# A change to a kernel

A Trainium2 kernel in raw Bass. Each change is traced through the code before it is run; then its result is given, and at the end why.

## The inputs

From the reference program:

~~~python
kernel_name = 'mk_seq_postln_d1_jaxref_r8_516b1a'
~~~

The reference program's inputs, by name, type and shape:

~~~text
L0_attn_X: float32 [8, 512, 128]
L0_attn_W_in: float32 [644, 128]
L0_attn_conv_w: float32 [384, 4]
L0_attn_conv_b: float32 [384]
L0_attn_dt_bias: float32 [4]
L0_attn_A_log: float32 [4]
L0_attn_D: float32 [4]
L0_attn_norm_w: float32 [256]
L0_attn_W_out: float32 [128, 256]
L0_ffn_w_qkv: float32 [128, 384]
L0_ffn_w_o: float32 [128, 128]
L0_ffn_g1: float32 [128]
L0_ffn_b1: float32 [128]
L0_ffn_wg: float32 [128, 8]
L0_ffn_w1: float32 [8, 128, 512]
L0_ffn_bb1: float32 [8, 512]
L0_ffn_w2: float32 [8, 512, 128]
L0_ffn_bb2: float32 [8, 128]
L0_ffn_g2: float32 [128]
L0_ffn_b2: float32 [128]
~~~

## The kernel

This version passes the check below. Parts that the changes do not touch are left out, as marked.

~~~python
import numpy as np
import concourse.bass as bass
from concourse import mybir
from contextlib import ExitStack
F32 = mybir.dt.float32
BF16 = mybir.dt.bfloat16
U32 = mybir.dt.uint32
ALU = mybir.AluOpType
ACT = mybir.ActivationFunctionType
AX = mybir.AxisListType
P = 128
BATCH, SEQ, D = 8, 512, 128
TILES = SEQ // P
EPS = 1e-5
DI, NS, MH, HD, TAPS = 256, 64, 4, 64, 4
# ... lines 16 to 18 left out
class Row:
    def __init__(self, it, p):
        self.it, self.p = it, p
    def __call__(self, per, k):
        return self.it * (2 * per) + (self.p * per + k)
# ... lines 24 to 39 left out
        self.row, self.n = row, 0
# ... lines 41 to 51 left out
def mamba_layer(nc, X, W_in, conv_w, conv_b, dt_bias, A_log, Dskip, norm_w, W_out, x1_dram):
    sems = []
    with ExitStack() as ctx:
        def sb(name, shape, dt=F32):
            return ctx.enter_context(nc.sbuf_tensor(name, shape, dt))
# ... lines 57 to 74 left out
        after = sb("after", [P, P])
# ... lines 76 to 114 left out
        ps = ctx.enter_context(nc.psum_tensor("psA", [P, 8, 512], F32))
        def bank(k, n=1):
            return ps[:, k:k + n, :].rearrange("p k n -> p (k n)")
# ... lines 118 to 365 left out
        def _(dve):
# ... lines 367 to 453 left out
            def states(row):
# ... lines 455 to 460 left out
                for c in range(1, TILES - 1):
# ... lines 462 to 466 left out
                    src = bank(2)[0:NS, DI:2 * DI] if c == 1 else bank(3)[0:NS, 0:DI]
                    nc.vector.tensor_tensor(hs[0:NS, c + 1, :], hs[0:NS, c + 1, :], src, ALU.add).then_inc(h_ready, 1)
# ... lines 469 to 701 left out
BASE = [0, E * REGION[0] + P]
# ... lines 703 to 711 left out
BIAS = D + FC
AH, DH = 16, 8
# ... lines 714 to 716 left out
GROUPS = AH // 4
VW = 32
def qkv_projection(nc, x1_dram, w_qkv, q_parts, k_parts, v_dram):
    sems = []
    with ExitStack() as ctx:
        def sb(name, shape, dt=F32):
            return ctx.enter_context(nc.sbuf_tensor(name, shape, dt))
# ... lines 724 to 737 left out
        ps = ctx.enter_context(nc.psum_tensor("psB0", [P, 8, 512], F32))
# ... lines 739 to 779 left out
        def _(act):
            def xT_copy(it, p):
# ... lines 782 to 785 left out
                nc.scalar.activation(xT[q][:, :], ps[:, 4 * q, :], ACT.Copy).then_inc(xT_sb, 1)
            def body(it, p, first, last):
# ... lines 788 to 791 left out
                for n, name in enumerate("qk"):
                    act.wait_ge(proj_ps, row(3, n + 1))
                    nc.scalar.activation(part[name][q][:, 0, :], ps[:, 4 * q + 1 + n, :], ACT.Copy,
                                         scale=SCALE[name]).then_inc(first_part, 1)
                act.wait_ge(proj_ps, row(3, 3))
                nc.scalar.activation(v[q][:, :, :].rearrange("p t n -> p (t n)"), ps[:, 4 * q + 3, :], ACT.Copy).then_inc(v_sb, 1)
# ... lines 798 to 803 left out
        def _(dve):
# ... lines 805 to 807 left out
            for it in range(0, BATCH // 2):
                for p in range(2):
                    row = Row(it, p)
                    dve.wait_ge(third_part, it * 4)
                    for n, name in enumerate("qk"):
                        dve.wait_ge(first_part, row(2, n + 1))
                        nc.vector.scalar_tensor_tensor(out=rest[name][p][:, :], in0=ps[:, 4 * p + 1 + n, :], scalar=SCALE[name],
# ... lines 815 to 820 left out
        def _(pe):
# ... lines 822 to 824 left out
            def turn(it, p):
# ... lines 826 to 829 left out
                for t in range(TILES):
                    ins = nc.tensor.transpose(ps[:, 4 * q, t * P:(t + 1) * P], x1[q][:, t, :], ident[:, :])
                ins.then_inc(xT_ps, 1)
            def body(it, p, first, last):
# ... lines 834 to 840 left out
                for n in range(2):
                    nc.tensor.matmul(ps[:, 4 * q + 1 + n, :], wqk[:, n, :, :].rearrange("p d h -> p (d h)"), xT[q][:, :],
                                     start=True, stop=True).then_inc(proj_ps, 1)
                for t in range(TILES):
                    ins = nc.tensor.matmul(ps[:, 4 * q + 3, t * P:(t + 1) * P], xT[q][:, t * P:(t + 1) * P],
# ... lines 846 to 850 left out
MAX_UNITS = [(qt, 4 * g + h, n) for g in range(GROUPS) for qt, n in ((0, 4), (1, 2), (2, 1), (3, 1)) for h in range(0, 4, n)]
EXP_UNITS = [(g, kt, h, n) for g in range(GROUPS) for kt, n in ((0, 1), (1, 1), (2, 2), (3, 4)) for h in range(0, 4, n)]
NMAX, NEXP, STEPS = len(MAX_UNITS), len(EXP_UNITS), GROUPS * TILES
EXP_COUNT = NEXP + 1
# ... lines 855 to 857 left out
PLACES = [("copy last pv", 0, 5), ("last heads", GROUPS - 1, 6), ("last divide", GROUPS - 1, 7), ("out", 0, 8), ("copy out", 0, 9),
          ("spread v", 0, 10), ("wo", 0, 10), ("residual", 0, 11), ("rstd", 0, 12), ("normalise", 0, 14), ("gain", 0, 15),
          ("copy pv", 0, 16), ("heads", 0, 17), ("divide", 0, 18), ("turn h", 0, 20), ("copy h", 0, 21), ("logits", 0, 22),
          ("copy pv", 1, 27), ("heads", 1, 28), ("divide", 1, 29), ("gate", 0, 31), ("ranks", 0, 32),
          ("max rows", 0, 38), ("copy pv", 2, 38), ("split max", 0, 39), ("heads", 2, 41), ("divide", 2, 42)]
# ... lines 863 to 871 left out
TAIL = {"copy last pv": 1, "last heads": 1, "last divide": 2, "out": 2, "copy out": 3, "wo": 3, "residual": 4, "rstd": 4, "normalise": 5,
# ... lines 873 to 881 left out
def schedule(b):
    out, done = [], 0
    last_unit = {g * TILES + kt: u for u, (g, kt, _, _) in enumerate(EXP_UNITS)}
    for slot in range(NEXP):
        out.append(("exp", slot))
        upto = min(NMAX, (slot + 1) * NMAX // MAX_DONE_AT)
        out += [("max", u) for u in range(done, upto)]
        done = upto
        out += [("last pv", s) for s, u in last_unit.items() if u + PV_LAG == slot + NEXP]
# ... lines 891 to 894 left out
        out += [("late scatter", i) for i, at in enumerate(SCATTER_AT) if at == slot + NEXP]
# ... lines 896 to 900 left out
    assert done == NMAX
    return out
def after():
    out = []
    for beat in range(AFTER_BEAT, max(NORM_AT) + 10):
# ... lines 906 to 908 left out
        out += [("late scatter", i) for i, k in enumerate(SCATTER_AT) if k == at + NEXP]
        if at == 0:
            out += [("last pv", g * TILES + kt) for u, (g, kt, h, n) in enumerate(EXP_UNITS) if h + n == 4 and u + PV_LAG >= NEXP]
        out += [(what, GROUPS - 1 if what in ("last heads", "last divide") else 0) for what, k in TAIL.items() if k == at]
# ... lines 913 to 922 left out
def exps_done(row, u):
    return row(EXP_COUNT, EXP_COUNT if u == NEXP - 1 else 0 if u == -1 else u + 1 if u >= 0 else u)
def repeated(ap, n):
    return bass.AP(tensor=ap.tensor, offset=ap.offset, ap=[[0, n]] + [list(x) for x in ap.ap])
def attention_and_experts(nc, x1_dram, q_parts, k_parts, v_dram, w_o, g1, b1, wg, w1, bb1, w2, bb2, g2, b2, slots, results, out):
    sems = []
    with ExitStack() as ctx:
        def sb(name, shape, dt=F32):
            return ctx.enter_context(nc.sbuf_tensor(name, shape, dt))
# ... lines 932 to 964 left out
        rstd = sb("rstd_c", [P, TILES])
        wgs = sb("wgs", [P, E])
        before16, ones16 = sb("before16", [P, P], BF16), sb("ones16", [P, P], BF16)
        rank = sb("rank", [P, E])
        count = pair("count", [P, E])
        rows_of = sb("rows_of", [P, TOPK, ALL_TILES])
        fill_at, fill_idx = pair("fill_at", [P, E]), pair("fill_idx", [P, E], U32)
        filler, nowhere = sb("filler", [P, PAY]), sb("nowhere", [P, 1])
        pay = [pair(f"pay{k}_", [P, TILES, PAY]) for k in range(TOPK)]
        hT = sb("hT_r", [P, SEQ])
        lg, lg2, key = sb("lg", [P, TILES, E]), sb("lg2", [P, TILES, E]), sb("key", [P, TILES, E])
        m = [sb(f"m{k}", [P, TILES, 1]) for k in range(TOPK)]
        kmax = sb("kmax", [P, TILES, 1])
        sel = sb("sel", [P, TOPK, TILES, E])
        cnt = sb("cnt", [P, TILES + 1, E], BF16)
        ex, den = sb("ex", [P, TILES]), sb("den_r", [P, TILES])
        pos = sb("pos", [P, TILES, E])
        pick = sb("pick", [P, TOPK, TILES, E])
        idx = pair("idx", [P, TOPK, TILES], U32)
        J, M = max(PART_TILES), [TILES * rows for rows in PART_ROWS]
        full, passed = [sb(f"full{g}", [1, E, M[g]]) for g in range(2)], sb("passed", [1, E, max(M)])
        table = sb("table", [1, 4, JOBS], U32)
        need, upto = sb("need", [1, E, 1]), sb("upto_p", [1, E + 1])
        number, ids = sb("number", [1, J]), sb("ids", [1, E])
        cmp = sb("cmp", [1, J, E])
        whose, begin, live, slot = sb("whose", [1, J, 1]), sb("begin", [1, J, 1]), sb("live", [1, J, 1]), sb("slot", [1, J, 1])
        h_all = sb("h_all", [P, ALL_TILES, D])
        w2s = sb("w2s", [P, E * F])
        biases = sb("biases", [P, E, BIAS])
        b2b, g2b = sb("b2b", [P, D]), sb("g2b", [P, D])
        hin = [sb(f"hin{k}", [P, PAY]) for k in range(RING)]
        y = [sb(f"y_e{k}", [P, D]) for k in range(RING)]
        hTe = pair("hT_e", [P, P])
        def over(at, end, *what):
            made = []
            for name, shape in what:
                made.append(nc.alloc_sbuf_tensor_at(name, shape, F32, offset=at))
                at += 4 * int(np.prod(shape[1:]))
            assert at <= end, (at, end)
            return made
        w1t = over(first_qk, first_qk + 8192, *[(f"w1t{k}", [P, F]) for k in range(4)])
        pre = over(first_qk + 8192, first_qk + 12288, *[(f"pre{k}", [P, FC, P]) for k in range(2)])
        gT = over(first_qk + 12288, first_qk + 16384, *[(f"gT{k}", [P, FC, P]) for k in range(2)])
        ys = over(first_qk + 16384, first_qk + 24576, *[(f"ys{k}", [P, TOPK, TILES, D]) for k in range(2)])
        x1r = over(first_qk + 24576, past_qk, *[(f"x1r{k}", [P, TILES, D]) for k in range(2)])
        s0, s1, n1, n2, rl, o = [over(second_qk + 4096 * k, first_qk, *[(f"{n}{q}_l", [P, TILES, D]) for q in range(2)])
                                 for k, n in enumerate(("s0", "s1", "n1", "n2", "r", "o"))]
# ... lines 1012 to 1018 stand in the diff
        def y_bank(j):
# ... lines 1020 to 1026 stand in the diff
        s_ps, mx_ready = sem("s_ps"), sem("mx_ready")
        mxT_ps, mpart_ready, mrows = sem("mxT_ps"), sem("mpart_ready"), [sem(f"mrows{p}") for p in range(2)]
        e_ps, exp_ready, masked, pv_ps = sem("e_ps"), sem("exp_ready"), sem("masked"), sem("pv_ps")
        oT_sb, oTt_ps, otok_ready = sem("oT_sb"), sem("oTt_ps"), sem("otok_ready")
        oT2_ps, oT2_sb, o_ps, x1r_loaded = sem("oT2_ps"), sem("oT2_sb"), sem("att_o_ps"), sem("x1r_loaded")
        r_ready, var_ready, rstd_ready, nrm_ready = sem("att_r"), sem("att_var"), sem("att_rstd"), sem("att_nrm")
        gain_done, h_ready = sem("gain_done"), sem("att_h_ready")
        wg_loaded, moe_loaded, route_consts = sem("wg_loaded"), sem("moe_loaded_early"), sem("route_constants")
        hT_ps, hT_sb, lg_ps, ids_ready = sem("hT_ps"), sem("hT_sb"), sem("lg_ps"), sem("ids_ready")
        chosen, gate_exp, pos_ps = sem("chosen"), sem("gate_exp"), sem("pos_ps")
        copied = [sem(f"copied{p}") for p in range(2)]
        scattered = [sem(f"scattered{b}") for b in range(BATCH)]
        planned, filled, dead_filled = [sem(f"planned{g}") for g in range(2)], [sem(f"filled{g}") for g in range(2)], sem("dead_filled")
        dve_own = sem("dve_own_c")
        biases_loaded = sem("moe_biases")
        h_loaded, stored = [sem(f"slots_loaded{k}") for k in range(RING)], [sem(f"results_stored{k}") for k in range(RING)]
        w1_loaded = [sem(f"w1_loaded{k}") for k in range(4)]
        ehT_ps, ehT_sb, up_ps, pre_ready, g_ready = sem("ehT_ps"), sem("ehT_sb"), sem("up_ps"), sem("pre_ready"), sem("g_ready")
        y_ps, y_ready, gated = sem("y_ps"), sem("ey_ready"), sem("gated")
        moe_in, x1_in, out_stored = [[sem(f"{n}{p}") for p in range(2)] for n in ("moe_loaded", "x1_in", "out_stored")]
        half_sum, sum_ready, x1_shifted = sem("moe_half_sum"), sem("moe_sum"), sem("x1_shifted")
        stats_ready, lvar_ready = [sem(f"lstats{k}") for k in range(2)], [sem(f"lvar_ready{k}") for k in range(2)]
        eps_added, lrstd_ready = [sem(f"leps{k}") for k in range(2)], [sem(f"lrstd_ready{k}") for k in range(2)]
        shift_ready = [sem(f"lshift{k}") for k in range(2)]
        n1_ready, gain_ready, lr_ready, o_ready = sem("ln1_ready"), sem("lgain_ready"), sem("lr_ready"), sem("o_ready")
        pool_passed, dve_passed, pe_passed = sem("pool_passed_c"), sem("dve_passed_c"), sem("pe_passed_c")
# ... lines 1053 to 1058 stand in the diff
        def offset(eng, row, j, bound):
            return eng.value_load(table[0:1, row, j:j + 1], min_val=0, max_val=bound)
        def part(b):
            return 0 if b < SPLIT else 1
        def times(it, p):
            return it + p // 2 + 1
        def row_tiles(it, p):
            return bass.ds(it * (2 * TILES) + p * TILES, TILES)
        QK_LOADS = 2 * PARTS * 16
        def load_group(sp, it, p, g):
            q, src, heads = p % 2, it * 2 + p, slice(4 * g, 4 * g + 4)
            for s in range(PARTS):
                at = s * PARTS * DH
                sp.dma_start(qx[q][at:at + PARTS * DH, heads, :],
                             q_parts[src].rearrange("j (d h) n -> (j d) h n", d=DH)[:, heads, :]).then_inc(qk_loaded[q][g], 16)
                k = k_parts[src, s].rearrange("(d h) n -> d h n", d=DH)[:, heads, :]
                sp.dma_start(kx[q][at:at + PARTS * DH, heads, :], repeated(k, PARTS)).then_inc(qk_loaded[q][g], 16)
        def load_v(sp, it, p):
            sp.dma_start(vtok[p % 2][:, :, :], v_rows[it * 2 + p]).then_inc(v_loaded[p % 2], 16)
        def store_max(sp, it, p):
            row, q = Row(it, p), p % 2
            sp.wait_ge(mpart_ready, row(4, 4))
            for s in range(PARTS):
                sp.dma_start(qx[q][QK_ROWS + s:QK_ROWS + s + 1, :, :].rearrange("p h (t n) -> p (h t) n", n=P),
                             mparts[:, s, :]).then_inc(mrows[q], 16)
        def copy_h(sp, it, p):
            q = p % 2
            sp.wait_ge(h_ready, Row(it, p)(1, 1))
            sp.dma_start(pay[0][q][:, :, 0:D], pay[1][q][:, :, 0:D]).then_inc(copied[q], 16)
            sp.dma_start(h_all[:, row_tiles(it, p), :], pay[1][q][:, :, 0:D]).then_inc(copied[q], 16)
        @block.sync
        def _(sp):
            for g in range(GROUPS):
                load_group(sp, 0, 0, g)
            load_v(sp, 0, 0)
            sp.dma_start(wo[:, :], w_o).then_inc(w_loaded, 16)
            sp.dma_start(g1b[:, :], over_partitions(g1)).then_inc(w_loaded, 16)
            sp.dma_start(b1b[:, :], over_partitions(b1)).then_inc(w_loaded, 16)
            sp.dma_start(wgs[:, :], wg).then_inc(wg_loaded, 16)
            sp.wait_ge(kones_made, 1)
            for q in range(2):
                sp.dma_start(kx[q][QK_ROWS:MAX_ROWS, :, :], kones[:, :].unsqueeze(1).broadcast_to([PARTS, AH, SEQ])).then_inc(kones_loaded, 16)
            for g in range(GROUPS):
                load_group(sp, 0, 1, g)
            load_v(sp, 0, 1)
            store_max(sp, 0, 0)
            def body(it, p, first, loads, last):
# ... lines 1106 to 1112 left out
                for g in range(GROUPS):
                    if g == GROUPS - 1 and not last:
                        store_max(sp, it, p + 1)
                    if loads:
                        sp.wait_ge(e_ps, row(NEXP, (g + 1) * NEXP // GROUPS))
# ... lines 1118 to 1160 left out
            def load_norm(b):
                q = b % 2
                if b in (0, SPLIT):
# ... lines 1164 to 1166 left out
                    if b == 0:
                        sp.wait_ge(e_ps, BATCH * NEXP)
# ... lines 1169 to 1177 left out
            sp.wait_ge(e_ps, (BATCH - 1) * NEXP)
# ... lines 1179 to 1199 left out
        def _(pool):
# ... lines 1201 to 1287 left out
                pool.wait_ge(eps_added[k], b + 1)
                nc.gpsimd.tensor_tensor(lrs[k][q][:, :], lrs[k][q][:, :], minus_half[:, :], ALU.pow).then_inc(lrstd_ready[k], 1)
            def gain2(b):
                q = b % 2
                if b >= 2:
                    wait_apart(pool, lr_ready, b - 1, pool_passed)
                pool.wait_ge(n1_ready, b + 1)
                nc.gpsimd.tensor_tensor(n2[q][:, :, :], n1[q][:, :, :], g2b[:, :].unsqueeze(1).broadcast_to([P, TILES, D]),
                                        ALU.mult).then_inc(gain_ready, 1)
            def body(it, p, first, last, items):
                row = Row(it, p)
                for what, n in items:
                    if what == "exp":
                        g, kt, h0, heads = EXP_UNITS[n]
                        if h0 + heads == 4:
                            step = g * TILES + kt
                            wait_apart(pool, exp_ready, exps_done(row, n), pool_passed)
                            nc.gpsimd.affine_select(out=pb[step % PBUF][:, :, 0:P], in_=pb[step % PBUF][:, :, 0:P],
                                                    compare_op=ALU.is_ge, fill=0.0, base=0,
                                                    pattern=[[0, 4], [1, P]], channel_multiplier=-1).then_inc(masked, 1)
                    elif what == "spread v" and not last:
                        if not first:
                            pool.wait_ge(pv_ps, row(STEPS, 0))
                        spread_v(pool, it, p + 1)
                    elif what == "rstd" and not first:
                        norm(it, p - 1)
                    elif what == "gain" and not first:
                        gain(it, p - 1)
                    elif what == "scatter" and not first:
                        scatter(it, p - 1, n)
                    elif what == "late scatter" and it * 2 + p >= 2:
                        scatter((it * 2 + p - 2) // 2, p % 2, n)
                    elif what == "fill":
                        fill(part(it * 2 + p - 1 if it * 2 + p == BATCH else 0), n)
                    elif what == "beat" and 0 <= n - 2 < JOBS:
                        store_result(n - 2)
                    elif what == "shift x1":
                        shift_x1(n)
                    elif what == "rstd 1":
                        last_rstd(n, 0)
                    elif what == "gain 2":
                        gain2(n)
                    elif what == "rstd 2":
                        last_rstd(n, 1)
            all_items(pool, body)
        @block.scalar
        def _(act):
# ... lines 1335 to 1341 stand in the diff
                    act.wait_ge(pv_ps, used)
                nc.scalar.activation(pb[step % PBUF][:, h0:h0 + heads, 0:width], src, ACT.Exp).then_inc(exp_ready, 2 if u == NEXP - 1 else 1)
            def oT_copy(row, g):
                act.wait_ge(pv_ps, row(STEPS, TILES * g + TILES))
                act.wait_ge(oTt_ps, row(GROUPS, g))
                nc.scalar.activation(oT[:, :], ps[:, PV_BANK, :], ACT.Copy).then_inc(oT_sb, 1)
            def oT2_copy(row):
                act.wait_ge(oT2_ps, row(1, 1))
                act.wait_ge(o_ps, row(1, 0))
                nc.scalar.activation(oT2[:, :], ps[:, MISC, :], ACT.Copy).then_inc(oT2_sb, 1)
            def hT_copy(it, p):
                row, q = Row(it, p), p % 2
                act.wait_ge(hT_ps, row(1, 1))
                act.wait_ge(lg_ps, row(1, 0))
                nc.scalar.activation(hT[:, :], ps[:, MISC, :], ACT.Copy).then_inc(hT_sb, 1)
                act.wait_ge(h_ready, row(1, 1))
                for k in range(TOPK):
                    nc.scalar.activation(pay[k][q][:, :, D:D + 1].bitcast(U32).rearrange("p t a -> p (t a)"), rows_of[:, k, row_tiles(it, p)],
                                         ACT.Copy).then_inc(ids_ready, 1)
            def gate(row):
                act.wait_ge(chosen, row(CHAIN, DIFFERENCE))
                nc.scalar.activation(ex[:, :], den[:, :], ACT.Exp).then_inc(gate_exp, 1)
            def turned(j):
                act.wait_ge(ehT_ps, j + 1)
                wait(act, up_ps, j - 1)
                nc.scalar.activation(hTe[j % 2][:, :], ps[:, ht_bank(j), 0:P], ACT.Copy).then_inc(ehT_sb, 1)
            def gelu(j):
                act.wait_ge(pre_ready, j + 1)
                wait(act, y_ps, j - 1)
                nc.scalar.activation(gT[j % 2][:, :, :], pre[j % 2][:, :, :], ACT.Gelu_apprx_tanh).then_inc(g_ready, 1)
            def gate_result(j):
                act.wait_ge(y_ready, j + 1)
                nc.scalar.activation(y[j % RING][:, :], y[j % RING][:, :], ACT.Copy, scale=hin[j % RING][:, D + 1:D + 2]).then_inc(gated, 1)
            def first_norm(b):
                q = b % 2
                act.wait_ge(shift_ready[0], b + 1)
                wait(act, gain_ready, b - 1)
                for t in range(TILES):
                    ins = nc.scalar.activation(n1[q][:, t, :], s1[q][:, t, :], ACT.Identity, bias=shift[0][q][:, t:t + 1],
                                               scale=lrs[0][q][:, t:t + 1])
                ins.then_inc(n1_ready, 1)
            def second_norm(b):
                q = b % 2
                act.wait_ge(shift_ready[1], b + 1)
                wait(act, out_stored[q], 16 * (b // 2))
                for t in range(TILES):
                    ins = nc.scalar.activation(o[q][:, t, :], rl[q][:, t, :], ACT.Identity, bias=shift[1][q][:, t:t + 1],
                                               scale=lrs[1][q][:, t:t + 1])
                ins.then_inc(o_ready, 1)
            act.wait_ge(route_consts, CONSTS)
            def body(it, p, first, last, items):
                row, before = Row(it, p), Row(it, p - 1)
                for what, n in items:
                    if what == "exp":
                        exp_unit(row, n)
                    elif what == "copy pv":
                        oT_copy(row, n)
                    elif what == "copy last pv" and not first:
                        oT_copy(before, GROUPS - 1)
                    elif what == "copy out" and not first:
                        oT2_copy(before)
                    elif what == "copy h" and not first:
                        hT_copy(it, p - 1)
                    elif what == "gate" and not first:
                        gate(before)
                    elif what == "beat":
                        if 0 <= n + 2 < JOBS:
                            turned(n + 2)
                        if 0 <= n + 1 < JOBS:
                            gelu(n + 1)
                        if 0 <= n - 1 < JOBS:
                            gate_result(n - 1)
                    elif what == "norm 1":
                        first_norm(n)
                    elif what == "norm 2":
                        second_norm(n)
            all_items(act, body)
        @block.vector
        def _(dve):
            nc.vector.memset(kones[:, :], 1.0).then_inc(kones_made, 1)
            for q in range(2):
                nc.vector.memset(vx[q][:, :, :, :], 0.0).then_inc(vx_made, 1)
            dve.wait_ge(vx_made, 2)
            for q in range(2):
                nc.vector.memset(vx[q][:, :, :, DH:DH + 1], 1.0).then_inc(vx_made, 1)
            def max_unit(row, u, banks=S_BANKS):
                qt, h0, heads = MAX_UNITS[u]
# ... lines 1429 to 1435 stand in the diff
                src = ps[0:TILES * AH, MISC, 0:P]
                dve.wait_ge(mxT_ps, row(1, 1))
                if not (isinstance(it, int) and times(it, p - 1) <= 0):
                    dve.wait_ge(mrows[1 - q], times(it, p - 1) * 16 * PARTS)
                nc.vector.tensor_scalar(mparts[:, 0, :], src, -1.0, None, ALU.mult).then_inc(mpart_ready, 1)
                dve.wait_ge(mpart_ready, row(4, 1))
                nc.vector.scalar_tensor_tensor(out=mrest[:, :], in0=src, scalar=-1.0, in1=mparts[:, 0, :],
                                               op0=ALU.mult, op1=ALU.subtract).then_inc(mpart_ready, 1)
                dve.wait_ge(mpart_ready, row(4, 2))
                nc.vector.tensor_copy(mparts[:, 1, :], mrest[:, :]).then_inc(mpart_ready, 1)
                dve.wait_ge(mpart_ready, row(4, 3))
                nc.vector.tensor_tensor(mparts[:, 2, :], mrest[:, :], mparts[:, 1, :], ALU.subtract).then_inc(mpart_ready, 1)
            def heads(row, g):
                src = ps[:, MISC, :].rearrange("p (t r n) -> p t r n", t=TILES, r=4)
                dve.wait_ge(oTt_ps, row(GROUPS, g + 1))
                dve.wait_ge(otok_ready, row(2 * GROUPS, 2 * g))
                nc.vector.reciprocal(rc[:, :, :, :], src[:, :, :, DH:DH + 1]).then_inc(otok_ready, 1)
                dve.wait_ge(otok_ready, row(2 * GROUPS, 2 * g + 1))
                if g == 0:
                    dve.wait_ge(oT2_ps, row(1, 0))
                nc.vector.tensor_tensor(otok[:, :, g * 32:(g + 1) * 32].rearrange("p t (r d) -> p t r d", r=4),
                                        src[:, :, :, 0:DH], rc[:, :, :, :].broadcast_to([P, TILES, 4, DH]),
                                        ALU.mult).then_inc(otok_ready, 1)
            def residual(row):
                dve.wait_ge(o_ps, row(1, 1))
                dve.wait_ge(x1r_loaded, row(16, 16))
                nc.vector.tensor_tensor(r[:, :, :].rearrange("p t n -> p (t n)"), ps[:, MISC, :],
                                        r[:, :, :].rearrange("p t n -> p (t n)"), ALU.add).then_inc(r_ready, 1)
                dve.wait_ge(r_ready, row(1, 1))
                for t in range(TILES):
                    ins = nc.vector.bn_stats(bst[:, t, :], r[:, t, :])
                ins.then_inc(dve_own, 1)
                dve.wait_ge(rstd_ready, row(2, 0))
                wait_apart(dve, dve_own, row(1, 1), dve_passed)
                for t in range(TILES):
                    ins = nc.vector.bn_aggr(mv[:, t, :], bst[:, t, :])
                ins.then_inc(var_ready, 1)
            def normalise(row):
                dve.wait_ge(var_ready, row(1, 1))
                dve.wait_ge(rstd_ready, row(2, 2))
                for t in range(TILES):
                    ins = nc.vector.tensor_scalar(r[:, t, :], r[:, t, :], mv[:, t, 0:1], rstd[:, t:t + 1],
                                                  ALU.subtract, ALU.mult)
                ins.then_inc(nrm_ready, 1)
            def choose(it, p, i):
                row, q = Row(it, p), p % 2
                v = nc.vector
# ... lines 1483 to 1485 left out
                if i == 0:
                    dve.wait_ge(lg_ps, row(1, 1))
                    ins = v.tensor_copy(lg[:, :, :].rearrange("p t e -> p (t e)"), ps[:, MISC, 0:TILES * E])
# ... lines 1489 to 1509 left out
                elif i == 14:
                    dve.wait_ge(pos_ps, row(1, 1))
                    ins = v.tensor_tensor(pos[:, :, :], ps[:, MISC, 0:TILES * E].rearrange("p (t e) -> p t e", e=E),
                                          by_tile(count[part(it * 2 + p)][:, :].unsqueeze(1)), ALU.add)
                elif i == 15:
                    ends = count[part(it * 2 + p)]
                    ins = v.tensor_tensor(ends[:, :], ps[:, MISC, TILES * E:(TILES + 1) * E], ends[:, :], ALU.add)
# ... lines 1517 to 1534 left out
            def plan(g, i):
# ... lines 1536 to 1577 left out
                else:
                    row, src, number_, op = {21: (0, slot, BASE[g], ALU.add), 23: (1, whose, BIAS, ALU.mult),
                                             24: (2, whose, F, ALU.mult), 25: (3, whose, P, ALU.mult)}[i]
                    ins = v.tensor_scalar(table[:, row, FIRST_TILE[g]:FIRST_TILE[g] + n], src[:, 0:n, 0], float(number_), None, op)
# ... lines 1582 to 1588 left out
            def bias(j):
# ... lines 1590 to 1594 left out
                nc.vector.tensor_tensor(pre[j % 2][:, :, :], ps[:, UP_BANK + j % 2, :].rearrange("p (c n) -> p c n", c=FC),
                                        flat[:, bass.ds(at + D, FC)].unsqueeze(2).broadcast_to([P, FC, P]),
                                        ALU.add).then_inc(pre_ready, 1)
            def result(j):
# ... lines 1599 to 1601 left out
                nc.vector.tensor_tensor(y[j % RING][:, :], ps[:, y_bank(j), 0:D], flat[:, bass.ds(at, D)],
# ... lines 1603 to 1639 left out
            for u in range(NMAX):
                max_unit(Row(0, 0), u, FIRST_BANKS)
            max_rows(Row(0, 0), 0, 0)
            def body(it, p, first, last, items):
                row, before, after = Row(it, p), Row(it, p - 1), Row(it, p + 1)
                for what, n in items:
                    if what == "max" and not last:
                        max_unit(after, n)
                    elif what == "split max" and not last:
                        max_rows(after, it, p + 1)
                    elif what == "divide":
                        heads(row, n)
                    elif what == "last divide" and not first:
                        heads(before, n)
                    elif what == "residual" and not first:
                        residual(before)
                    elif what == "normalise" and not first:
                        normalise(before)
                    elif what == "choose" and not first:
                        choose(it, p - 1, n)
                    elif what == "plan":
                        plan(1 if it * 2 + p == BATCH else 0, n)
                    elif what == "beat":
                        if 0 <= n + 1 < JOBS:
                            bias(n + 1)
                        if 0 <= n < JOBS:
                            result(n)
                        if 0 <= n + 2 < JOBS:
                            find_bias(n + 2)
                    elif what == "sum 1":
                        moe_sum(n)
                    elif what == "sum 2":
                        moe_sum2(n)
                    elif what == "moments 1":
                        moments1(n)
                    elif what == "shift 1":
                        norm_shift(n, 0)
                    elif what == "residual 2":
                        last_residual(n)
                    elif what == "moments 2":
                        moments2(n)
                    elif what == "shift 2":
                        norm_shift(n, 1)
            dve.wait_ge(route_consts, CONSTS)
            all_items(dve, body)
        @block.tensor
        def _(pe):
            pe.wait_ge(consts, 6)
            def max_unit(row, it, p, u, banks=S_BANKS):
                qt, h0, heads = MAX_UNITS[u]
                q, width = p % 2, (qt + 1) * P
                if u % (NMAX // GROUPS) == 0:
                    pe.wait_ge(qk_loaded[q][h0 // 4], times(it, p) * QK_LOADS)
                n = row(NMAX, u + 1 - banks)
# ... lines 1694 to 1700 stand in the diff
                ins.then_inc(s_ps, 1)
            def max_rows(row):
                wait_apart(pe, mx_ready, row(NMAX, NMAX), pe_passed)
                nc.tensor.transpose(ps[0:TILES * AH, MISC, 0:P], mx[:, :, :].rearrange("p h t -> p (h t)"),
                                    ident[:, :]).then_inc(mxT_ps, 1)
            def exp_unit(row, it, p, u):
                g, kt, h0, heads = EXP_UNITS[u]
                q, width = p % 2, SEQ - kt * P
                if u == 0:
                    pe.wait_ge(mrows[q], times(it, p) * 16 * PARTS)
                free = exps_done(row, u - E_BANKS)
# ... lines 1712 to 1718 stand in the diff
            def pv(row, it, p, step):
                g, kt = divmod(step, TILES)
                q, width = p % 2, SEQ - kt * P
                if step == 0:
                    pe.wait_ge(vx_ready, row(1, 1))
                if kt == 0:
                    pe.wait_ge(oT_sb, row(GROUPS, g))
                pe.wait_ge(masked, row(STEPS, step + 1))
                for j in range(4):
                    ins = nc.tensor.matmul(ps[32 * j:32 * (j + 1), PV_BANK, kt * P:SEQ], vx[q][:, kt, 4 * g + j, :],
                                           pb[step % PBUF][:, j, 0:width], start=(kt == 0), stop=(kt == TILES - 1))
                ins.then_inc(pv_ps, 1)
            def heads(row, g):
                pe.wait_ge(oT_sb, row(GROUPS, g + 1))
                pe.wait_ge(otok_ready, row(2 * GROUPS, 2 * g))
                for t in range(TILES):
                    ins = nc.tensor.transpose(ps[:, MISC, t * P:(t + 1) * P], oT[:, t * P:(t + 1) * P], ident[:, :])
                ins.then_inc(oTt_ps, 1)
            def out_proj(row):
                pe.wait_ge(otok_ready, row(2 * GROUPS, 2 * GROUPS))
                for t in range(TILES):
                    ins = nc.tensor.transpose(ps[:, MISC, t * P:(t + 1) * P], otok[:, t, :], ident[:, :])
                ins.then_inc(oT2_ps, 1)
            def out_proj2(row):
                pe.wait_ge(oT2_sb, row(1, 1))
                for t in range(TILES):
                    ins = nc.tensor.matmul(ps[:, MISC, t * P:(t + 1) * P], oT2[:, t * P:(t + 1) * P], wo[:, :],
                                           start=True, stop=True)
                ins.then_inc(o_ps, 1)
            def turn_h(it, p):
                pe.wait_ge(h_ready, Row(it, p)(1, 1))
                for t in range(TILES):
                    ins = nc.tensor.transpose(ps[:, MISC, t * P:(t + 1) * P], pay[1][p % 2][:, t, 0:D], ident[:, :])
                ins.then_inc(hT_ps, 1)
            def logits(row):
                pe.wait_ge(hT_sb, row(1, 1))
                for t in range(TILES):
                    ins = nc.tensor.matmul(ps[:, MISC, t * E:(t + 1) * E], hT[:, t * P:(t + 1) * P], wgs[:, :],
                                           start=True, stop=True)
                ins.then_inc(lg_ps, 1)
            def ranks(row):
                pe.wait_ge(chosen, row(CHAIN, COUNTED))
                nc.tensor.matmul(ps[:, MISC, 0:(TILES + 1) * E], before16[:, :], cnt[:, :, :].rearrange("p t e -> p (t e)"),
                                 start=True, stop=False)
                for t in range(TILES):
                    later = TILES - t
                    ins = nc.tensor.matmul(ps[:, MISC, (t + 1) * E:(TILES + 1) * E].rearrange("p (t e) -> p t e", e=E), ones16[:, :],
                                           cnt[:, t, :].unsqueeze(1).broadcast_to([P, later, E]), start=False, stop=(t == TILES - 1))
                ins.then_inc(pos_ps, 1)
            for u in range(NMAX):
                max_unit(Row(0, 0), 0, 0, u, FIRST_BANKS)
            max_rows(Row(0, 0))
            pe.wait_ge(w_loaded, 48)
            pe.wait_ge(kones_loaded, 32)
            pe.wait_ge(vx_made, 4)
            pe.wait_ge(wg_loaded, 16)
            pe.wait_ge(route_consts, CONSTS)
            def turn(j):
                pe.wait_ge(h_loaded[j % RING], (j // RING + 1) * 16)
                if j >= EARLY_TILES:
                    pe.wait_ge(exp_ready, exps_done(Row(BATCH // 2 - 1, 1), NEXP - 1))
                wait(pe, ehT_sb, since(j, ht_bank))
                nc.tensor.transpose(ps[:, ht_bank(j), 0:P], hin[j % RING][:, 0:D], ident[:, :]).then_inc(ehT_ps, 1)
            def up(j):
                pe.wait_ge(ehT_sb, j + 1)
                pe.wait_ge(w1_loaded[j % 4], (j // 4 + 1) * 16)
                wait(pe, pre_ready, j - 1)
                for c in range(FC):
                    ins = nc.tensor.matmul(ps[:, UP_BANK + j % 2, c * P:(c + 1) * P], w1t[j % 4][:, c * P:(c + 1) * P],
                                           hTe[j % 2][:, :], start=True, stop=True)
                ins.then_inc(up_ps, 1)
            at_w2 = {}
            def find_w2(j):
                if j in FIRST_TILE:
                    pe.wait_ge(planned[FIRST_TILE.index(j)], PLAN)
                at_w2[j] = offset(pe, 2, j, (E - 1) * F)
# ... lines 1795 to 1800 stand in the diff
                for c in range(FC):
                    ins = nc.tensor.matmul(ps[:, y_bank(j), 0:D], gT[j % 2][:, c, :], w2s[:, bass.ds(at + c * D, D)],
                                           start=(c == 0), stop=(c == FC - 1))
                ins.then_inc(y_ps, 1)
            def body(it, p, first, last, items):
                row, before, after = Row(it, p), Row(it, p - 1), Row(it, p + 1)
                for what, n in items:
                    if what == "beat":
                        if 0 <= n < JOBS:
                            down(n)
                        if 0 <= n + 2 < JOBS:
                            up(n + 2)
                        if 0 <= n + 1 < JOBS:
                            find_w2(n + 1)
                        if 0 <= n + 3 < JOBS:
                            turn(n + 3)
                    elif what == "exp":
                        exp_unit(row, it, p, n)
                    elif what == "max" and not last:
                        max_unit(after, it, p + 1, n)
                    elif what == "max rows" and not last:
                        pe.wait_ge(otok_ready, row(2 * GROUPS, 2 * 2))
                        if not first:
                            pe.wait_ge(chosen, before(CHAIN, MOVED))
                        max_rows(after)
                    elif what == "pv":
                        pv(row, it, p, n)
                    elif what == "last pv" and not first:
                        pv(before, it, p - 1, n)
                    elif what == "heads":
                        if n == 0:
                            if not first:
                                pe.wait_ge(r_ready, before(1, 1))
                        elif n == 1 and not first:
                            pe.wait_ge(chosen, before(CHAIN, LOGITS_READ))
                        elif n == 2 and not last:
                            pe.wait_ge(mpart_ready, after(4, 2))
                        elif n == 2:
                            pe.wait_ge(chosen, before(CHAIN, MOVED))
                        heads(row, n)
                    elif what == "last heads" and not first:
                        heads(before, n)
                    elif what == "out" and not first:
                        out_proj(before)
                    elif what == "wo" and not first:
                        out_proj2(before)
                    elif what == "turn h" and not first:
                        if it * 2 + p < BATCH:
# ... lines 1849 to 1888 left out
~~~

## The check

Each version is built for the chip and then run in the instruction-level simulator with its race detector on. The run must end, and the outputs must be finite and agree with the reference within bounds. A version can fail by a data race, a semaphore race, a deadlock, NaN or inf, wrong values, a read of memory that it has not written, or a refusal by the build. The simulator fills memory that was never written with NaN and refuses most reads of bytes that still belong to an earlier tile.

## Change 1, to the kernel above

~~~diff
--- before.py
+++ after.py
@@ -1012,7 +1012,7 @@
         lbst, lmv, lrs, shift = [[pair(f"{n}{k}_l", sh) for k in range(2)]
                                  for n, sh in (("bst", [P, TILES, 6]), ("mv", [P, TILES, 2]), ("rs", [P, TILES]), ("shift", [P, TILES]))]
         ps = ctx.enter_context(nc.psum_tensor("psB", [P, 8, 512], F32))
-        S_BANK, E_BANK, PV_BANK, MISC = 0, 4, 6, 7
+        S_BANK, E_BANK, PV_BANK, MISC = 0, 3, 6, 7
         UP_BANK = 1
         def ht_bank(j):
             return 5 if j % 2 and j >= EARLY_TILES else 0
@@ -1020,7 +1020,7 @@
             return 4 if j % 2 and j >= EARLY_TILES else 3
         def since(j, bank):
             return max([0] + [i + 1 for i in range(j) if bank(i) == bank(j)])
-        S_BANKS, E_BANKS, FIRST_BANKS = 4, 2, 6
+        S_BANKS, E_BANKS, FIRST_BANKS = 3, 3, 6
         w_loaded, consts, vx_made = sem("wo_loaded"), sem("att_constants"), sem("vx_made")
         kones_made, kones_loaded = sem("kones_made"), sem("kones_loaded")
         qk_loaded, v_loaded, vx_ready = [[sem(f"qk_loaded{p}_{g}") for g in range(GROUPS)] for p in range(2)], [sem(f"v_loaded{p}") for p in range(2)], sem("vx_ready")
@@ -1053,6 +1053,11 @@
         block = ctx.enter_context(nc.Block())
         x1_rows = x1_dram.rearrange("b (t p) d -> b p t d", p=P)
         v_rows = v_dram.rearrange("b (t p) d -> b p t d", p=P)
+        def s_bank(row, u, banks):
+            b = row.it * 2 + row.p
+            return S_BANK + (u if b == 0 else (b - 1) * NMAX + u) % banks
+        def e_bank(row, u):
+            return E_BANK + ((row.it * 2 + row.p) * NEXP + u) % E_BANKS
         def wait(eng, sem, value):
             if value > 0:
                 eng.wait_ge(sem, value)
@@ -1335,7 +1340,7 @@
             def exp_unit(row, u):
                 g, kt, h0, heads = EXP_UNITS[u]
                 step, width = g * TILES + kt, SEQ - kt * P
-                src = ps[:, E_BANK + u % E_BANKS, 0:heads * width].rearrange("p (h n) -> p h n", n=width)
+                src = ps[:, e_bank(row, u), 0:heads * width].rearrange("p (h n) -> p h n", n=width)
                 act.wait_ge(e_ps, row(NEXP, u + 1))
                 used = row(STEPS, step + 1 - PBUF)
                 if not (isinstance(used, int) and used <= 0):
@@ -1429,7 +1434,7 @@
                 width = (qt + 1) * P
                 dve.wait_ge(s_ps, row(NMAX, u + 1))
                 nc.vector.tensor_reduce(mx[:, h0:h0 + heads, qt],
-                                        ps[:, S_BANK + u % banks, 0:heads * width].rearrange("p (h n) -> p h n", n=width),
+                                        ps[:, s_bank(row, u, banks), 0:heads * width].rearrange("p (h n) -> p h n", n=width),
                                         AX.X, ALU.max).then_inc(mx_ready, 1)
             def max_rows(row, it, p):
                 q = p % 2
@@ -1694,7 +1699,7 @@
                 if not isinstance(n, int) or n > 0:
                     pe.wait_ge(mx_ready, n)
                 for j in range(heads):
-                    out = ps[:, S_BANK + u % banks, j * width:(j + 1) * width]
+                    out = ps[:, s_bank(row, u, banks), j * width:(j + 1) * width]
                     nc.tensor.matmul(out, qx[q][0:QK_ROWS, h0 + j, qt * P:(qt + 1) * P],
                                      kx[q][0:QK_ROWS, h0 + j, 0:width], start=True, stop=False)
                     ins = nc.tensor.matmul(out[:, qt * P:width], ident16[:, :], hide[:, :], start=False, stop=True)
@@ -1712,7 +1717,7 @@
                 if not isinstance(free, int) or free > 0:
                     pe.wait_ge(exp_ready, free)
                 for j in range(heads):
-                    ins = nc.tensor.matmul(ps[:, E_BANK + u % E_BANKS, j * width:(j + 1) * width],
+                    ins = nc.tensor.matmul(ps[:, e_bank(row, u), j * width:(j + 1) * width],
                                            kx[q][0:MAX_ROWS, 4 * g + h0 + j, kt * P:(kt + 1) * P],
                                            qx[q][0:MAX_ROWS, 4 * g + h0 + j, kt * P:SEQ], start=True, stop=True)
                 ins.then_inc(e_ps, 1)
@@ -1795,6 +1800,7 @@
             def down(j):
                 if j == 0:
                     pe.wait_ge(moe_loaded, E * 16)
+                    pe.wait_ge(exp_ready, exps_done(Row(BATCH // 2 - 1, 1), NEXP - 1))
                 at = at_w2[j]
                 pe.wait_ge(g_ready, j + 1)
                 wait(pe, y_ready, since(j, y_bank))
~~~

### Trace

1. The hunks, in order.
   - `E_BANK` goes from 4 to 3. `S_BANK` 0, `PV_BANK` 6, `MISC` 7 and `UP_BANK` 1 stay.
   - `S_BANKS, E_BANKS` go from 4, 2 to 3, 3. `FIRST_BANKS` stays 6.
   - New helpers `s_bank(row, u, banks)` and `e_bank(row, u)` rotate over a count that runs across batches.
   - ACT `exp_unit` reads `ps[:, e_bank(row, u), ...]`.
   - DVE `max_unit` reads `ps[:, s_bank(...), ...]`.
   - PE `max_unit` and PE `exp_unit` write the same expressions.
   - PE `down(0)` gains `pe.wait_ge(exp_ready, exps_done(Row(BATCH // 2 - 1, 1), NEXP - 1))`.

2. Constants. `MAX_UNITS` has per group 1 + 2 + 4 + 4 = 11 entries, so `NMAX` = 44. `EXP_UNITS` has 4 + 4 + 2 + 1 = 11 per group, so `NEXP` = 44, `EXP_COUNT` = 45, `STEPS` = 16. Neither 44 nor 45 is special modulo 3 (44 % 3 = 2), so an index `u % 3` would jump at a batch edge. The helpers count across the edge instead.

3. Are the helpers legal at build time? `row.it` and `row.p` exist in `Row`. Code such as `if it * 2 + p < BATCH` and `count[part(it * 2 + p)]` treats `it` as a Python integer, so the bank is a plain integer. `Row(it, p + 1)` with p = 1 gives it*2 + 2, the next batch, so an out-of-range p does no harm. Both helpers are defined before the blocks that call them. The operands remain one-bank PSUM views, and shapes are unchanged.

4. Exp rotation: does the PE wait for the reader of the bank it overwrites? Unit u of batch b has count G = 44b + u and bank 3 + G % 3, so its predecessor in the bank is G − 3. The wait is `exps_done(row, u - E_BANKS)`.
   - Batch 0, u = 0..2: for u = 0 and 1 the values are −3 and −2, and for u = 2 it is 0; all are skipped. u = 3 waits 1, that is unit 0.
   - Batch 1, u = 0: G = 44, bank 5. The predecessor is G = 41, unit 41 of batch 0, whose increment brings `exp_ready` to 42. The wait is 45 − 3 = 42.
   - Batch 1, u = 1: the predecessor is unit 42, count 43; the wait is 45 − 2 = 43.
   - Batch 1, u = 2: the predecessor is unit 43, which adds 2, count 45; the wait is `row(45, 0)` = 45.
   - Batch 7, u = 43: waits 315 + 41 = 356, unit 40 of that batch.
   
   Every case matches. ACT uses the same helper with the same row, and `e_ps` carries `row(NEXP, u + 1)`.

5. First use of banks 3, 4, 5 by exps: the first batch's max units occupy banks 0..5 through `u % 6`. Can exp unit 0 overwrite one still being reduced? PE `exp_unit` at u = 0 waits `mrows[0]` at 48. Those stores follow `mpart_ready` 4, which follows the transpose of `mx`. `max_rows` runs on the PE after a wait on `mx_ready` 44, by name and arguments; the body of `wait_apart` is left out. All 44 reductions are therefore done.

6. Max rotation. Batch b ≥ 1 uses (44(b − 1) + u) % 3, and the wait is `row(44, u + 1 - 3)`.
   - Batch 1, u = 0 writes bank 0 and waits 42. The last first-batch user of bank 0 is unit 42 (42 % 6 = 0), whose count is 43. The wait is one short by itself. However `max_rows(Row(0, 0))` stands earlier on the PE and waits for 44, which covers it.
   - Batch 1, u = 1 writes bank 1, last used by unit 43; the same earlier wait covers it.
   - Batch 2, u = 0: index 44, bank 2; its predecessor is index 41, unit 41 of batch 1, count 86. The wait is 88 − 2 = 86.
   - Batch 7, u = 43: waits 308 + 41 = 349, which is unit 40 of that batch.
   
   Write and read sides share the helper, so no bank is mismatched.

7. Do S and E regions meet after batch 0? S is 0..2, E is 3..5, PV 6, MISC 7; they are disjoint. The Trainium skill's PSUM page says that two engines on one bank and quadrant at once raise an error, so this disjointness matters. `start=True` clears bits over the written bank and quadrants, which also stay separate; inside a max bank each head's pair finishes before the next head starts.

8. Expert banks against exps. `up` uses 1 and 2, now S only, and batch 7 has no later max units. `ht_bank` uses 0, or 5 for odd j ≥ `EARLY_TILES`, where `turn` waits for all exps. `y_bank` uses 4 only for j ≥ `EARLY_TILES`, after that turn. `y_bank` 3 for other tiles was an S bank and is now an E bank. Can `down(0)` write bank 3 while ACT reads it? The new wait value is `Row(3, 1)(45, 45)` = 315 + 45 = 360, the final `exp_ready`. Every later `down` is behind it on the PE. The race is closed.

9. Can that wait hang? The PE takes items in order. If beat 0 came before the PE's last `("exp", slot)` of batch 7, then 360 could never be reached. The placement of beats inside `schedule`, and the values of `AFTER_BEAT` and `EARLY_TILES`, are left out. `after()` runs beats from `AFTER_BEAT` on, once every exp has been issued; a beat 0 there is safe against the exp matmuls. The `EARLY_TILES` condition in `y_bank` hints that some downs might be early, but `turn` three tiles ahead accounts for early tiles by itself. The point stays open.

10. A second way to hang: ACT's last exps wait `pv_ps` at `row(16, 16 - PBUF)`, and the last pv items come in `after()`. `PBUF` and `PV_LAG` are left out. `turn` for j ≥ `EARLY_TILES` already needs the same 360 on the same queue, though perhaps in a later beat. No printed line shows a cycle.

11. Semaphore races: `exp_ready` is incremented by ACT alone, and `mx_ready` by DVE alone, each in queue order. The added wait uses the value that `turn` already uses.

12. Weighing. The rotation is exact at batch edges, the first-batch change of modulus is covered by the `max_rows` wait, and the shared bank 3 is covered by the wait for 360. The riskiest new access is `down` writing bank 3, closed by that added line. The remaining doubt is a deadlock if beat 0 lies before the last exps on the PE, which the printed lines do not show. The forecast is a pass, with deadlock as the main alternative.

Verdict before the run: it passes the check (chance of passing: 62 in 100).

### Result

The version passed the check. It also gave the right result on a Trainium2 chip.

## Why change 1 passed

A near version failed with a data race:

~~~text
PsumBankConflict: PSUM bank conflict (core 0): PE WRITE(psB) and the earlier Activation READ(psB) both use PSUM bank 3, partitions 0-31, and nothing orders them: the earlier instruction is Activation instruction #263 and engine PE is only synchronized with Activation instructions through #262.
Prior Instruction I-7479 : ACT Activation wait:S[pv_ps]>=11 out=[dt.float32@pb2_set+1024:[[2048, 128], [512, 2], [1, 256]]] in=[dt.float32@psB_set+1536:[[4096, 128], [1, 512]], 0, 1, 0] func=ActivationFunctionType.Exp  update:S[exp_ready]++1
[cut]
~~~

From that version to this one (the hunks that bear on the fault; 2 others are left out):

~~~diff
--- before.py
+++ after.py
@@ -1054,4 +1054,9 @@
         x1_rows = x1_dram.rearrange("b (t p) d -> b p t d", p=P)
         v_rows = v_dram.rearrange("b (t p) d -> b p t d", p=P)
+        def s_bank(row, u, banks):
+            b = row.it * 2 + row.p
+            return S_BANK + (u if b == 0 else (b - 1) * NMAX + u) % banks
+        def e_bank(row, u):
+            return E_BANK + ((row.it * 2 + row.p) * NEXP + u) % E_BANKS
         def wait(eng, sem, value):
             if value > 0:
@@ -1336,5 +1341,5 @@
                 g, kt, h0, heads = EXP_UNITS[u]
                 step, width = g * TILES + kt, SEQ - kt * P
-                src = ps[:, E_BANK + u % E_BANKS, 0:heads * width].rearrange("p (h n) -> p h n", n=width)
+                src = ps[:, e_bank(row, u), 0:heads * width].rearrange("p (h n) -> p h n", n=width)
                 act.wait_ge(e_ps, row(NEXP, u + 1))
                 used = row(STEPS, step + 1 - PBUF)
@@ -1713,5 +1718,5 @@
                     pe.wait_ge(exp_ready, free)
                 for j in range(heads):
-                    ins = nc.tensor.matmul(ps[:, E_BANK + u % E_BANKS, j * width:(j + 1) * width],
+                    ins = nc.tensor.matmul(ps[:, e_bank(row, u), j * width:(j + 1) * width],
                                            kx[q][0:MAX_ROWS, 4 * g + h0 + j, kt * P:(kt + 1) * P],
                                            qx[q][0:MAX_ROWS, 4 * g + h0 + j, kt * P:SEQ], start=True, stop=True)
~~~

The weak spot is the exp rotation at a batch edge. Three banks do not divide 44 units, yet the PE frees a bank by `exps_done(row, u - E_BANKS)`, which means three units earlier in the running order. `e_bank` counts `(row.it * 2 + row.p) * NEXP + u`, so the bank's previous user is always that unit: batch 1, unit 0 takes bank 5, last read by unit 41 (count 42), and waits 42.

The near version used `E_BANK + u % E_BANKS`. Unit 0 of batch 1 then returned to bank 3, last read by unit 42 (count 43), while still waiting for 42. The message matches: the read starts at element 1536, bank 3, with two heads of width 256 going to the third and fourth heads of `pb2`, which fits unit 42, and PE was synchronized one Activation instruction short. The writing matmul is cut from the message, so unit 0 of batch 1 is likely the other party.

The rule comes from the code and the message: the awaited count, or another wait that the PE has already passed, must cover the bank's last reader. The PSUM page adds that such a collision errs on the chip; the near version there is not run. In the kernel before the change, 44 % 2 = 0 kept `u % E_BANKS` in step. For `down`, which writes bank 3, the new wait for 360 orders it after all exps.

The trace in hindsight. The forecast was right. Step 4 decided it: running the exp wait across the batch edge, 42 against unit 41, then 43 against unit 42, then 45 against unit 43, is exactly what the near version got wrong. Step 8 closed the other shared bank, with 360 = 8 × 45.

Step 2 is false in "Neither 44 nor 45 is special modulo 3": 45 % 3 = 0. Nothing rested on it, since banks follow the 44 units.

Steps 9 and 10 left a hang open on the unprinted beat placement, `AFTER_BEAT`, `PBUF` and `PV_LAG`; the pass, on the chip as well, settles that no hang occurs. Step 5 relied in part on the unprinted body of `wait_apart`.

To carry over. When the number of rotating PSUM banks changes, check that it divides the units per batch or that the index runs on across batches, and recount the awaited semaphore value against the bank's last reader for the first units of the second batch.
